# A change to a kernel

A Trainium2 kernel in Tile for eight cores. Each change is traced through the code before it is run; then its result is given, and at the end why.

## The inputs

From the reference program:

~~~python
kernel_name = 'mk_macaron_d1_jaxref_r8_1eaaf5'
_drawn_inputs = setup_float32
def setup_float32(seed: int=0):
    np.random.seed(seed)
    _w = jnp.asarray
    def _L0_attn_setup():
        import jax, jax.numpy as jnp
        import numpy as np
        key = jax.random.key(0)
        ks = jax.random.split(key, 5)
        Bsz, T, d = (8, 256, 128)
        x = jax.random.normal(ks[0], (Bsz, T, d), dtype=jnp.float32)
        W_in = jax.random.normal(ks[1], (d, d), dtype=jnp.float32) * (1.0 / np.sqrt(d))
        b_in = jnp.zeros((d,), dtype=jnp.float32)
        log_A = -jnp.ones((d,), dtype=jnp.float32)
        B_vec = jax.random.normal(ks[2], (d,), dtype=jnp.float32) * 0.05
        C = jax.random.normal(ks[3], (d, d), dtype=jnp.float32) * 0.05
        D = jnp.zeros((d,), dtype=jnp.float32)
        return {'x': x, 'W_in': W_in, 'b_in': b_in, 'log_A': log_A, 'B_vec': B_vec, 'C': C, 'D': D}
    _L0_attn_in = _L0_attn_setup()
    def _L0_ffn_setup():
        import jax, jax.numpy as jnp
        import numpy as np
        NUM_EXPERTS = 8
        EXPERT_CAPACITY = 2.0
        key = jax.random.key(0)
        k1, k2, k3, k4 = jax.random.split(key, 4)
        B, T, C, H, E = (4, 512, 128, 512, NUM_EXPERTS)
        x = jax.random.normal(k1, (B, T, C), jnp.float32)
        gate_w = jax.random.normal(k2, (C, E), jnp.float32) * 0.02
        w1 = jax.random.normal(k3, (E, C, H), jnp.float32) * 0.02
        w2 = jax.random.normal(k4, (E, H, C), jnp.float32) * 0.02
        return {'x': x, 'gate_w': gate_w, 'w1': w1, 'w2': w2}
    _L0_ffn_in = _L0_ffn_setup()
    _d = {'L0_attn_x': _L0_attn_in['x'], 'L0_attn_W_in': _L0_attn_in['W_in'], 'L0_attn_b_in': _L0_attn_in['b_in'], 'L0_attn_log_A': _L0_attn_in['log_A'], 'L0_attn_B_vec': _L0_attn_in['B_vec'], 'L0_attn_C': _L0_attn_in['C'], 'L0_attn_D': _L0_attn_in['D'], 'L0_ffn_gate_w': _L0_ffn_in['gate_w'], 'L0_ffn_w1': _L0_ffn_in['w1'], 'L0_ffn_w2': _L0_ffn_in['w2']}
    _x0 = _d['L0_attn_x']
    _d['L0_attn_x'] = jax.random.normal(jax.random.fold_in(jax.random.key(0), 1), (16, 256, 128), dtype=_x0.dtype)
    del _x0
    return _d
def setup_float32(seed=0):
    import zlib
    import numpy as np
    out = dict(_drawn_inputs(seed))
    spreads = {'L0_attn_b_in': (0.0, 2.0), 'L0_attn_log_A': (-1.0, 0.6), 'L0_attn_D': (0.0, 0.1)}
    factors = {'L0_ffn_gate_w': 5.288, 'L0_ffn_w1': 4.719, 'L0_ffn_w2': 4.641}
    for name, (base, spread) in spreads.items():
        noise = np.random.default_rng([zlib.crc32(name.encode()), seed]).standard_normal(out[name].shape)
        drawn = base * np.exp(spread * noise) if base else spread * noise
        out[name] = jnp.asarray(drawn.astype(out[name].dtype))
    for name, factor in factors.items():
        out[name] = (out[name] * factor).astype(out[name].dtype)
    return out
def setup_inputs():
    return {k: jnp.asarray(v).astype(jnp.bfloat16) for k, v in setup_float32(0).items()}
~~~

## The kernel

This version passes the check below.

~~~python
import numpy as np
import ml_dtypes
from concourse import bass, mybir
from concourse.masks import make_identity
from concourse.libnrt import ArmIdentity, get_dma_mask_from_physical
F32 = mybir.dt.float32
BF16 = mybir.dt.bfloat16
ALU = mybir.AluOpType
ACT = mybir.ActivationFunctionType
AX = mybir.AxisListType
P = 128
E = 8
K = 64
H = 512
EPS = 1e-5
BIG = 256.0
ND = 2
W = P + E
def input_shard_spec():
    return {"L0_attn_x": (("core_a", "core_b", "hbm"), None, None)}
def _constants(nc):
    bf = ml_dtypes.bfloat16
    ident = np.eye(P, dtype=np.float32)
    strict = np.triu(np.ones((P, P), np.float32), 1)
    slots = np.broadcast_to(np.arange(K, dtype=np.float32) - BIG, (P, K))
    c2 = np.concatenate([strict, strict + ident, strict - BIG * ident, slots], 1).astype(bf)
    return nc.inline_tensor(c2, name="c2")
def kernel(tc, ins, outs):
    nc = tc.nc
    x_in = ins["L0_attn_x"]
    out = outs[0]
    c2_d = _constants(nc)
    arms = [ArmIdentity(k, n=512) for k in range(512)]
    at = {(k // 128, arm.logical): arm.pa for k, arm in enumerate(arms)}
    with (
        tc.tile_pool(name="const", bufs=1) as const,
        tc.tile_pool(name="work", bufs=2) as work,
        tc.tile_pool(name="small", bufs=2) as small,
        tc.tile_pool(name="hbuf", bufs=6) as hbuf,
        tc.tile_pool(name="hdense", bufs=ND) as hdense,
        tc.tile_pool(name="acc", bufs=1, space=bass.MemoryType.PSUM) as acc,
        tc.tile_pool(name="ps", bufs=6, space=bass.MemoryType.PSUM) as ps,
    ):
        def psum(shape, dt=F32):
            return ps.tile(shape, dt, name="t", tag="t")
        def warm(n, cols=256, after=None):
            w = psum([P, 512])
            for _ in range(n):
                mm = nc.tensor.matmul(w[:, 0:cols], lhsT=junk[:, 0:P], rhs=junk[:, 0:cols], start=True, stop=True)
                if after is not None:
                    tc.add_manual_dep(mm.ins, after.ins.name, mybir.DependencyInfo(
                        mybir.DependencyClass.Sync, mybir.DependencyReason.DATA), reason="pace")
        order = tc.manual_schedule(engines={
            mybir.EngineType.PE, mybir.EngineType.Activation, mybir.EngineType.DVE, mybir.EngineType.Pool})
        order.__enter__()
        xb = const.tile([P, 2, 2, P], BF16, name="xb")
        nc.sync.dma_start(out=xb[:], in_=x_in.rearrange("b (p j) c -> p b j c", j=2))
        gate_b = const.tile([P, E], BF16, name="gate_b")
        nc.scalar.dma_start(out=gate_b[:], in_=ins["L0_ffn_gate_w"][:, :])
        nc.scalar.preload_act_table_set("natural_log_exp_and_others")
        w1 = const.tile([P, E, H], BF16, name="w1")
        w2 = const.tile([P, E, 2, 2 * W], BF16, name="w2")
        w2t = const.tile([P, 1, E * H], BF16, name="w2t")
        def load_w1(lo, hi):
            nc.sync.dma_start(out=w1[:, lo:hi, :], in_=ins["L0_ffn_w1"][lo:hi].rearrange("e c h -> c e h"))
        def load_w2(lo, hi):
            nc.sync.dma_start(
                out=w2[:, lo:hi, :, E:2 * W - E].rearrange("p e q n -> p (e q) n"),
                in_=ins["L0_ffn_w2"][lo:hi].rearrange("e h c -> (e h) c").rearrange(
                    "(r p i) c -> p r (i c)", p=P, i=2))
        load_w1(0, ND)
        load_w2(0, ND)
        nc.sync.dma_start_transpose(out=w2t[:], in_=ins["L0_ffn_w2"].rearrange("e h c -> (e h) c"))
        c2 = const.tile([P, 3 * P + K], BF16, name="c2")
        nc.sync.dma_start(out=c2[:], in_=c2_d[:, :])
        load_w1(ND, E)
        load_w2(ND, E)
        win = const.tile([P, P], BF16, name="win")
        nc.sync.dma_start(out=win[:], in_=ins["L0_attn_W_in"][:, :])
        brow = const.tile([1, P], BF16, name="brow")
        nc.sync.dma_start(out=brow[:], in_=ins["L0_attn_b_in"].rearrange("(o p) -> o p", o=1))
        junk = const.tile([P, 512], BF16, name="junk")
        nc.vector.memset(junk[:], 0.0)
        ident_f = const.tile([P, P], F32, name="ident_f")
        make_identity(nc, ident_f[:])
        ident_t = const.tile([P, P], BF16, name="ident_t")
        nc.vector.tensor_copy(ident_t[:], ident_f[:])
        ident_b = ident_t[:]
        center_t = const.tile([P, P], BF16, name="center_t")
        nc.vector.tensor_scalar(out=center_t[:], in0=ident_f[:], scalar1=1.0 / P, scalar2=None, op0=ALU.subtract)
        center_b = center_t[:]
        strict_b = c2[:, 0:P]
        incl_b = c2[:, P:2 * P]
        self_b = c2[:, 2 * P:3 * P]
        slots_b = c2[:, 3 * P:3 * P + K]
        ones_b = const.tile([P, 256], BF16, name="ones_b")
        nc.gpsimd.memset(ones_b[:], 1.0)
        eps = const.tile([P, 1], F32, name="eps")
        nc.gpsimd.memset(eps[:], EPS)
        vec_b = const.tile([P, 3], BF16, name="vec_b")
        for i, n in enumerate(("L0_attn_log_A", "L0_attn_B_vec", "L0_attn_D")):
            nc.gpsimd.dma_start(out=vec_b[:, i:i + 1], in_=ins[n].rearrange("(p o) -> p o", o=1))
        cmat = const.tile([P, P], BF16, name="cmat")
        nc.gpsimd.dma_start(out=cmat[:], in_=ins["L0_attn_C"][:, :])
        every = const.tile([P, 7, 2, 256], BF16, name="every")
        xa = [acc.tile([P, 512], F32, name=f"xa{b}") for b in range(2)]
        xrow = [xa[b][:, 0:2 * (W + E)].rearrange("p (j n) -> p j n", j=2) for b in range(2)]
        xacc = [xrow[b][:, :, E:W] for b in range(2)]
        scores = [xrow[b][:, :, 0:E] for b in range(2)]
        chunks = [(j, b) for j in range(2) for b in range(2)]
        gate_f = const.tile([P, E], F32, name="gate_f")
        gate_hl = const.tile([P, 2, E], BF16, name="gate_hl")
        def slot(c):
            return 2 * (c % 2) + c // 2
        class Stats:
            def __init__(self):
                self.st = small.tile([P, 4, 6], F32, name="st")
                self.mv = small.tile([P, 4, 2], F32, name="mv")
                self.ln = small.tile([P, 4], F32, name="lnv")
                self.rstd = small.tile([P, 4], F32, name="rstd")
            def moments(self, chunk, cs, between=lambda: None):
                for c in cs:
                    nc.vector.bn_stats(out=self.st[:, slot(c), :], in_=chunk(*chunks[c]))
                between()
                for c in cs:
                    nc.vector.bn_aggr(out=self.mv[:, slot(c), :], in_=self.st[:, slot(c), :])
            def scale(self, cs):
                nc.scalar.activation(out=self.ln[:, cs], in_=self.mv[:, cs, 1], func=ACT.Ln, bias=eps[:, 0:1])
                nc.scalar.activation(out=self.rstd[:, cs], in_=self.ln[:, cs], func=ACT.Exp, scale=-0.5)
        def ffn(layer, done):
            stats = Stats()
            mx = small.tile([P, 4], F32, name="mx")
            mx_b = mx[:].rearrange("p (j b) -> p b j", j=2)
            z = small.tile([P, 4, E], F32, name="z")
            z_j = z[:].rearrange("p (j b) e -> p j b e", j=2)
            def top(b):
                nc.vector.tensor_reduce(out=mx_b[:, b], in_=scores[b], axis=AX.X, op=ALU.max)
            n, lo = (W + E, 0) if layer == 0 else (P, E)
            def w1_part(e, i):
                at_ = 256 * (i // 2) + i % 2
                return w1[:, e, at_:at_ + 255:2]
            def w2_part(e, i):
                if layer == 0:
                    at_ = W * (i % 2)
                    return slice(E * (i % 2), E * (i % 2) + W), w2[:, e, i // 2, at_:at_ + W]
                at_ = E + P * (i % 2)
                return slice(E, W), w2[:, e, i // 2, at_:at_ + P]
            if layer == 0:
                chunk = lambda j, b: xb[:, b, j, :]
                warm(8)
                g_ps = psum([P, E])
                xt_ps = [psum([P, 2, P], BF16), psum([P, 2, P], BF16)]
                for c, (j, b) in enumerate(chunks):
                    nc.tensor.transpose(xt_ps[j][:, b, :], chunk(j, b), ident_b)
                    if c == 1:
                        nc.tensor.matmul(g_ps[:], lhsT=center_b, rhs=gate_b[:], start=True, stop=True)
                for b in range(2):
                    for j in range(2):
                        nc.tensor.matmul(xacc[b][:, j, :], lhsT=ident_b, rhs=xb[:, b, j, :],
                                         start=j == 0, stop=True, skip_group_check=True)
                warm(1)
                xt = work.tile([P, 2, 2, P], BF16, name="xt0")
                nc.scalar.copy(gate_hl[:, 0, :], g_ps[:])
                nc.scalar.copy(xt[:, 0], xt_ps[0][:])
                nc.scalar.copy(xt[:, 1], xt_ps[1][:])
                stats.moments(chunk, range(4), lambda: nc.vector.tensor_tensor(
                    out=gate_hl[:, 1, :], in0=g_ps[:], in1=gate_hl[:, 0, :], op=ALU.subtract))
                stats.scale(slice(0, 4))
                nc.scalar.copy(gate_f[:], g_ps[:])
                for c, (j, b) in enumerate(chunks):
                    for i in range(2):
                        nc.tensor.matmul(xrow[b][:, j, 0:E], lhsT=xt[:, j, b, :], rhs=gate_hl[:, i, :],
                                         start=False, stop=i == 1, skip_group_check=True)
                warm(8)
            else:
                chunk = lambda j, b: xacc[b][:, j, :]
                for b in range(2):
                    stats.moments(chunk, (b, 2 + b))
                    stats.scale(slice(2 * b, 2 * b + 2))
                    top(b)
            mv, rstd = stats.mv, stats.rstd
            xnb = work.tile([P, 4, P], BF16, name="xnb")
            if layer == 1:
                nmr = small.tile([P, 2], F32, name="nmr")
                nc.gpsimd.tensor_tensor(out=nmr[:], in0=mv[:, 0:2, 0], in1=rstd[:, 0:2], op=ALU.mult)
                nc.gpsimd.tensor_scalar(out=nmr[:], in0=nmr[:], scalar1=-1.0, scalar2=None, op0=ALU.mult)
            def normalize(c):
                nc.vector.tensor_scalar(
                    out=xnb[:, c, :], in0=chunk(*chunks[c]), scalar1=mv[:, slot(c), 0:1],
                    scalar2=rstd[:, slot(c):slot(c) + 1], op0=ALU.subtract, op1=ALU.mult)
            def normalize_act(c):
                nc.scalar.activation(out=xnb[:, c, :], in_=chunk(*chunks[c]), func=ACT.Identity,
                                     bias=nmr[:, slot(c):slot(c) + 1], scale=rstd[:, slot(c):slot(c) + 1])
            if layer == 0:
                for b in range(2):
                    top(b)
            for b in range(2):
                nc.vector.tensor_tensor(
                    out=z[:].rearrange("p (j b) e -> p b j e", j=2)[:, b], in0=scores[b],
                    in1=mx_b[:, b].unsqueeze(2).to_broadcast([P, 2, E]), op=ALU.subtract)
            nc.vector.tensor_tensor(
                out=z_j, in0=z_j,
                in1=rstd[:].rearrange("p (b j) -> p j b", b=2).unsqueeze(3).to_broadcast([P, 2, 2, E]), op=ALU.mult)
            normalize(layer)
            if layer == 1:
                normalize_act(0)
            nc.scalar.activation(out=z[:], in_=z[:], func=ACT.Exp)
            if layer == 1:
                normalize_act(2)
            else:
                nc.scalar.activation(out=a_pos[:], in_=vec_b[:, 0:1], func=ACT.Exp)
            nc.scalar.preload_act_table_set("gelu_and_others")
            sm = small.tile([P, 4], F32, name="sm")
            nc.vector.tensor_reduce(out=sm[:], in_=z[:], axis=AX.X, op=ALU.add)
            nc.vector.reciprocal(out=sm[:], in_=sm[:])
            p = small.tile([P, 4, E], F32, name="p")
            nc.vector.tensor_tensor(
                out=p[:], in0=z[:], in1=sm[:].unsqueeze(2).to_broadcast([P, 4, E]), op=ALU.mult)
            for c in (1, 2) if layer == 0 else (3,):
                normalize(c)
            pb = small.tile([P, 4, E, 2], BF16, name="pb")
            nc.gpsimd.tensor_scalar(out=pb[:], in0=p[:].unsqueeze(3).to_broadcast([P, 4, E, 2]), scalar1=0.5,
                                    scalar2=None, op0=ALU.mult)
            pt_ps = psum([32, P])
            nc.tensor.transpose(pt_ps[:], p[:].rearrange("p c e -> p (c e)"), ident_f[:])
            pt = small.tile([32, P], F32, name="pt")
            v = small.tile([32, K + 1], F32, name="v")
            nc.gpsimd.memset(v[:, 0:1], BIG)
            xt = work.tile([P, 4, P], BF16, name="xnt")
            first = (0, 1, 2, 3) if layer == 0 else (1, 0, 2, 3)
            hd = [hdense.tile([P, 4, 4, P], BF16, name="hd") for _ in range(ND)]
            yd = [hdense.tile([P, 4, n], BF16, name="yd") for _ in range(ND)]
            def dense1(d, parts=range(4), lo_=0, hi_=4):
                for i in parts:
                    h_ps = psum([P, 4, P])
                    nc.tensor.matmul(h_ps[:, lo_:hi_].rearrange("p c k -> p (c k)"), lhsT=w1_part(d, i),
                                     rhs=xt[:, lo_:hi_].rearrange("p c k -> p (c k)"), start=True, stop=True)
                    nc.scalar.activation(out=hd[d][:, i, lo_:hi_], in_=h_ps[:, lo_:hi_], func=ACT.Gelu)
            def dense2(d, half):
                y_ps = psum([P, 2, W + E])
                for c in range(2):
                    for i in range(4):
                        w, rhs = w2_part(d, i)
                        nc.tensor.matmul(y_ps[:, c, w], lhsT=hd[d][:, i, 2 * half + c, :], rhs=rhs,
                                         start=i == 0, stop=i >= 2, skip_group_check=True)
                return y_ps
            for r in range(8):
                src = pt if r else pt_ps
                nc.vector.max(out=v[:, 8 * r + 1:8 * r + 9], in_=src[:])
                if r == 0 and layer == 0:
                    normalize(3)
                if r < 7:
                    nc.vector.match_replace(
                        out=pt[:], in_to_replace=v[:, 8 * r + 1:8 * r + 9], in_values=src[:], imm_value=-1.0)
            turned = []
            for c in range(4):
                if c % 2 == 0:
                    turned.append(psum([P, 2, P], BF16))
                nc.tensor.transpose(turned[c // 2][:, c % 2, :], xnb[:, first[c], :], ident_b)
            nc.scalar.copy(xt[:, 0:2], turned[0][:])
            for half in range(2):
                dense1(0, range(0, 2), 2 * half, 2 * half + 2)
                if half == 0:
                    nc.scalar.copy(xt[:, 2:4], turned[1][:])
                dense1(0, range(2, 4), 2 * half, 2 * half + 2)
            dense1(1, (0, 1))
            if layer == 0:
                products = gate_products()
                next(products)
                next(products)
                state_constants()
            dense1(1, (2, 3))
            slots = iter([(0, 0), (0, 1), (1, 0), (1, 1)])
            first_kept, last_kept = [], []
            def dense_piece(kept):
                piece = next(slots, None)
                if piece:
                    kept.append((*piece, dense2(*piece)))
            def keep(engine_copy, kept):
                for d, half, y_ps in kept:
                    engine_copy(yd[d][:, 2 * half:2 * half + 2], y_ps[:, :, lo:lo + n])
            dense_piece(first_kept)
            if layer == 1:
                dense_piece(first_kept)
                warm(4)
            vb = small.tile([32, K + 1], F32, name="vb")
            nc.vector.stream_shuffle(vb[:], v[:], [(i + 16) % 32 for i in range(32)])
            vm = small.tile([16, K + 1], F32, name="vm")
            nc.vector.tensor_tensor_scan(
                out=vm[:], data0=v[0:16, :], data1=vb[0:16, ::-1], initial=-1.0, op0=ALU.max, op1=ALU.min)
            thr = vm[:, K:K + 1]
            tb_ps = psum([P, 16])
            nc.tensor.matmul(tb_ps[:], lhsT=thr.to_broadcast([16, P]), rhs=ident_f[0:16, 0:16],
                             start=True, stop=True)
            keep(nc.vector.tensor_copy, first_kept[0:1])
            dense_piece(last_kept)
            mk = small.tile([P, 2, 2, 16], BF16, name="mk")
            p_j = p[:].rearrange("p (j b) e -> p j (b e)", j=2)
            for i, op in enumerate((ALU.is_gt, ALU.is_equal)):
                nc.vector.tensor_tensor(
                    out=mk[:, :, i, :], in0=p_j, in1=tb_ps[:].unsqueeze(1).to_broadcast([P, 2, 16]), op=op)
            pos_ps = psum([P, 2, 2, 16])
            for j in range(2):
                nc.tensor.matmul(pos_ps[:, j], lhsT=incl_b if j else self_b, rhs=mk[:, 0],
                                 start=j == 0, stop=False, skip_group_check=True)
                for jj in range(2):
                    nc.tensor.matmul(pos_ps[:, j, 1, :], lhsT=ones_b[:, 0:P], rhs=mk[:, jj, 0, :],
                                     start=False, stop=False, skip_group_check=True)
                nc.tensor.matmul(pos_ps[:, j], lhsT=self_b if j else strict_b, rhs=mk[:, 1],
                                 start=False, stop=True, skip_group_check=True)
            keep(nc.vector.tensor_copy, first_kept[1:2])
            dense_piece(last_kept)
            dense_piece(last_kept)
            keep(nc.scalar.copy, last_kept)
            pos = small.tile([P, 4, E, 2], BF16, name="pos")
            nc.vector.tensor_reduce(
                out=pos[:].rearrange("p (j b) e d -> p j (b e) d", j=2),
                in_=pos_ps[:].rearrange("p j g r -> p j r g").unsqueeze(3).to_broadcast([P, 2, 16, 2, 2]),
                axis=AX.X, op=ALU.min)
            s = work.tile([P, 4, 4, 2, K], BF16, name="s")
            xin = work.tile([P, E, 2, K], BF16, name="xin")
            st_sb = work.tile([P, 4, 4, P], BF16, name="st_sb")
            def paired(v):
                return v.rearrange("p c e (k d) -> p c e k d", d=2)
            def onehot(q):
                nc.vector.tensor_tensor(
                    out=paired(s[:, q]),
                    in0=slots_b.rearrange("p (k d) -> p k d", d=2).unsqueeze(1).unsqueeze(1)
                    .to_broadcast([P, 4, 2, K // 2, 2]),
                    in1=pos[:, :, 2 * q:2 * q + 2].unsqueeze(3).to_broadcast([P, 4, 2, K // 2, 2]),
                    op=ALU.is_equal)
            def gather(q):
                g_ps = psum([P, 2, 2, K])
                for b in range(2):
                    for j in range(2):
                        nc.tensor.matmul(g_ps[:, b], lhsT=xnb[:, 2 * j + b, :], rhs=s[:, q, 2 * j + b],
                                         start=j == 0, stop=j == 1)
                return g_ps
            def gathered(q, g_ps, copy=nc.scalar.copy):
                copy(
                    xin[:, 2 * q:2 * q + 2], g_ps[:].rearrange("p b e k -> p e b k"))
            sw = {}
            def weigh(q):
                sw[q] = hbuf.tile([P, 4, 2, K], BF16, name="sw")
                nc.vector.tensor_tensor(
                    out=paired(sw[q][:]), in0=paired(s[:, q]),
                    in1=pb[:, :, 2 * q:2 * q + 2].unsqueeze(3).to_broadcast([P, 4, 2, K // 2, 2]), op=ALU.mult)
            def transpose_s(q):
                if layer == 0:
                    nc.sync.dma_start_transpose(out=st_sb[:, q], in_=sw[q][:].rearrange("p c e k -> p (c e k)"))
                    return
                st_ps = psum([P, 4, P], BF16)
                for c in range(4):
                    nc.tensor.transpose(st_ps[:, c, :], sw[q][:, c].rearrange("p e k -> p (e k)"), ident_b)
                nc.vector.tensor_copy(st_sb[:, q], st_ps[:])
            hb = {}
            def ffn1(e):
                h_ps = psum([P, 4, P])
                for i in range(4):
                    nc.tensor.matmul(
                        h_ps[:, i, :], lhsT=w1_part(e, i), rhs=xin[:, e].rearrange("p b k -> p (b k)"),
                        start=True, stop=True)
                hb[e] = hbuf.tile([P, 4, P], BF16, name="hb")
                nc.scalar.activation(out=hb[e][:], in_=h_ps[:], func=ACT.Gelu)
            yb = {}
            def ffn2(q, b, copy):
                y_ps = psum([P, W + E])
                for i in range(4):
                    for e in (0, 1):
                        w, rhs = w2_part(2 * q + e, i)
                        nc.tensor.matmul(y_ps[K * e:K * e + K, w], lhsT=hb[2 * q + e][:, i, K * b:K * b + K],
                                         rhs=rhs, start=i == 0, stop=i >= 2, skip_group_check=True)
                yb[q, b] = hbuf.tile([P, n], BF16, name="yb")
                copy(yb[q, b][:], y_ps[:, lo:lo + n])
            def combine(q, b):
                for j in range(2):
                    nc.tensor.matmul(xrow[b][:, j, lo:lo + n], lhsT=st_sb[:, q, 2 * j + b, :], rhs=yb[q, b][:],
                                     start=False, stop=q == 3, skip_group_check=True)
            def weigh_dense():
                nc.gpsimd.tensor_scalar(
                    out=wd[:], in0=pos[:, :, 0:ND, 0], scalar1=K - BIG,
                    scalar2=None, op0=ALU.is_lt)
                nc.gpsimd.tensor_tensor(out=wd[:], in0=wd[:], in1=pb[:, :, 0:ND, 0], op=ALU.mult)
                for c in (0, 2, 1, 3):
                    j, b = chunks[c]
                    at_ = first.index(c)
                    nc.gpsimd.tensor_scalar(
                        out=part[:, b, j], in0=yd[0][:, at_, :], scalar1=wd[:, c, 0:1], scalar2=None, op0=ALU.mult)
            def sum_dense(b):
                for c in (b, 2 + b):
                    j = chunks[c][0]
                    nc.vector.scalar_tensor_tensor(
                        out=yds[:, b, j], in0=yd[1][:, first.index(c), :], scalar=wd[:, c, 1:2], in1=part[:, b, j],
                        op0=ALU.mult, op1=ALU.add)
            def combine_dense(b):
                for j in range(2):
                    nc.tensor.matmul(xrow[b][:, j, lo:lo + n], lhsT=ident_b, rhs=yds[:, b, j],
                                     start=False, stop=False, skip_group_check=True)
            wd = small.tile([P, 4, ND], F32, name="wd")
            part = work.tile([P, 2, 2, n], BF16, name="part")
            yds = work.tile([P, 2, 2, n], BF16, name="yds")
            weigh_dense()
            if layer == 1:
                warm(2)
            onehot(1)
            onehot(2)
            gathered(1, gather(1))
            onehot(3)
            gathered(2, gather(2))
            weigh(1)
            if layer == 0:
                transpose_s(1)
            weigh(2)
            gathered(3, gather(3), nc.vector.tensor_copy)
            if layer == 0:
                transpose_s(2)
                weigh(3)
                transpose_s(3)
            ffn1(2)
            ffn1(3)
            if layer == 1:
                transpose_s(1)
            ffn1(4)
            ffn1(5)
            if layer == 0:
                next(products)
            else:
                weigh(3)
                transpose_s(2)
            ffn1(6)
            ffn1(7)
            if layer == 0:
                nc.scalar.preload_act_table_set("natural_log_exp_and_others")
            else:
                sum_dense(0)
                transpose_s(3)
                sum_dense(1)
            if layer == 0:
                sum_dense(0)
                sum_dense(1)
                combine_dense(0)
            ffn2(1, 0, nc.vector.tensor_copy)
            ffn2(1, 1, nc.vector.tensor_copy)
            ffn2(2, 0, nc.vector.tensor_copy)
            if layer == 0:
                ffn2(2, 1, nc.vector.tensor_copy)
            ffn2(3, 0, nc.vector.tensor_copy)
            if layer == 0:
                ffn2(3, 1, nc.vector.tensor_copy)
            if layer == 0:
                next(products, None)
            combine(1, 0)
            combine(2, 0)
            if layer == 1:
                combine_dense(1)
            combine(3, 0)
            done(0, yds)
            if layer == 1:
                ffn2(2, 1, nc.scalar.copy)
                ffn2(3, 1, nc.scalar.copy)
            if layer == 0:
                combine_dense(1)
            for q in range(1, 4):
                combine(q, 1)
            done(1, yds)
        def gate_products():
            wg_ps = psum([P, E, 4, E])
            for e in range(E):
                for i in range(4):
                    at_ = H * e + 256 * (i // 2) + i % 2
                    nc.tensor.matmul(wg_ps[:, e, i, :], lhsT=w2t[:, 0, at_:at_ + 255:2], rhs=gate_hl[:, 0, :],
                                     start=True, stop=True)
            yield
            for i in range(2):
                nc.scalar.copy(
                    w2[:, :, :, 0:E] if i == 0 else w2[:, :, :, 2 * W - E:2 * W],
                    wg_ps[:].rearrange("p e (q i) g -> p i e q g", i=2)[:, i])
            yield
            ct_ps = psum([P, P], BF16)
            nc.tensor.transpose(ct_ps[:], cmat[:], ident_b)
            ct = work.tile([P, P], BF16, name="ct")
            nc.scalar.copy(ct[:], ct_ps[:])
            yield
            cg_ps = psum([P, E])
            for i in range(2):
                nc.tensor.matmul(cg_ps[:], lhsT=ct[:], rhs=gate_hl[:, i, :], start=i == 0, stop=i == 1)
            nc.scalar.activation(out=cb_f[:, 0:E], in_=cg_ps[:], func=ACT.Copy, scale=vec[:, 1:2])
        a_pos = const.tile([P, 1], F32, name="a_pos")
        vec = const.tile([P, 3], F32, name="vec")
        cb_f = const.tile([P, W], F32, name="cb_f")
        a_bc = const.tile([P, 256], F32, name="a_bc")
        diag_d = const.tile([P, W], BF16, name="diag_d")
        cb_hl = const.tile([P, 2, W], BF16, name="cb_hl")
        def state_constants():
            nc.gpsimd.tensor_copy(vec[:], vec_b[:])
            nc.gpsimd.memset(a_bc[:], 0.0)
            nc.gpsimd.tensor_scalar(out=a_bc[:], in0=a_bc[:], scalar1=a_pos[:, 0:1], scalar2=None, op0=ALU.subtract)
            nc.gpsimd.tensor_scalar(
                out=diag_d[:, E:W], in0=ident_b, scalar1=vec[:, 2:3], scalar2=None, op0=ALU.mult)
            nc.gpsimd.tensor_scalar(
                out=diag_d[:, 0:E], in0=gate_f[:], scalar1=vec[:, 2:3], scalar2=None, op0=ALU.mult)
            nc.gpsimd.tensor_scalar(
                out=cb_f[:, E:W], in0=cmat[:], scalar1=vec[:, 1:2], scalar2=None, op0=ALU.mult)
        stats = Stats()
        xn = work.tile([P, 2, 2, P], BF16, name="xn")
        def normalize(b, j):
            i = 2 * b + j
            nc.vector.tensor_scalar(
                out=xn[:, b, j, :], in0=xacc[b][:, j, :], scalar1=stats.mv[:, i, 0:1],
                scalar2=stats.rstd[:, i:i + 1], op0=ALU.subtract, op1=ALU.mult)
        gb = small.tile([P, 2, 2, E], F32, name="gb")
        def state_front(b, _):
            stats.moments(lambda j, b: xacc[b][:, j, :], (b, 2 + b))
            nc.scalar.copy(gb[:, b], xrow[b][:, :, W:W + E])
            stats.scale(slice(2 * b, 2 * b + 2))
            if b:
                for at_ in ((0, 0), (0, 1), (1, 0), (1, 1)):
                    normalize(*at_)
        ffn(0, state_front)
        nc.gpsimd.tensor_copy(cb_hl[:, 0, :], cb_f[:])
        nc.gpsimd.tensor_tensor(out=cb_hl[:, 1, :], in0=cb_f[:], in1=cb_hl[:, 0, :], op=ALU.subtract)
        nc.gpsimd.memset(every[:], 0.0)
        warm(3, 512)
        xt_ps = [psum([P, 2, P], BF16), psum([P, 2, P], BF16)]
        xt = work.tile([P, 2, 2, P], BF16, name="xtb")
        u_ps = [psum([P, 256]), psum([P, 256])]
        hs = work.tile([P, 2, P, 2], BF16, name="hs")
        for b in range(2):
            nc.tensor.matmul(u_ps[b][:], lhsT=brow[:], rhs=ones_b[0:1, :], start=True, stop=False)
        def turn(b):
            for j in range(2):
                nc.tensor.transpose(xt_ps[b][:, j, :], xn[:, b, j, :], ident_b)
            nc.scalar.copy(xt[:, b], xt_ps[b][:])
        def scan(b):
            nc.tensor.matmul(u_ps[b][:], lhsT=win[:], rhs=xt[:, b].rearrange("d j p -> d p j"),
                             start=False, stop=True)
            nc.vector.tensor_tensor_scan(
                out=hs[:, b].rearrange("s p j -> s (p j)"), data0=a_bc[:], data1=u_ps[b][:], initial=0.0,
                op0=ALU.mult, op1=ALU.add)
        def skip(b):
            for j in range(2):
                nc.tensor.matmul(xrow[b][:, j, 0:W], lhsT=xt[:, b, j, :], rhs=diag_d[:],
                                 start=False, stop=False, skip_group_check=True)
            nc.tensor.matmul(xrow[b][:, :, 0:E], lhsT=ident_f[:], rhs=gb[:, b],
                             start=False, stop=False, skip_group_check=True)
        def emit(b):
            for j in range(2):
                for i in range(2):
                    nc.tensor.matmul(xrow[b][:, j, 0:W], lhsT=hs[:, b, :, j], rhs=cb_hl[:, i, :],
                                     start=False, stop=i == 1, skip_group_check=True)
        turn(0)
        warm(2)
        turn(1)
        scan(0)
        skip(0)
        warm(1)
        scan(1)
        warm(2)
        emit(0)
        skip(1)
        emit(1)
        warm(18)
        mine = const.tile([P, 2, 2, P], BF16, name="mine")
        def finish(b, yds):
            if b:
                nc.scalar.copy(mine[:, b], xacc[b])
            else:
                nc.vector.tensor_tensor(out=mine[:, b], in0=xacc[b], in1=yds[:, b], op=ALU.add)
        ffn(1, finish)
        order.__exit__(None, None, None)
        with tc.collective(replica_groups=[list(range(8))], shared_outs=[every[:]], sems=4) as cc:
            for arm in tc.SwitchCoreId([mybir.EngineType.Pool]):
                node, rank = int(arm) // 128, arm.logical % 8
                root = at[node, arm.logical - rank]
                if rank:
                    for b in range(2):
                        cc.remote_dma(
                            every[:, rank - 1, b, :], mine[:, b].rearrange("p j c -> p (j c)"),
                            remote_sem=cc.sems[2 * b + rank // 4], pid=root.pnc, routing_id=root.rid,
                            dma_engine_mask=get_dma_mask_from_physical(arm.pa.phys, root.phys))
                else:
                    cc.wait_entry_barrier(synchronizes=[])
                    inc = [get_dma_mask_from_physical(at[node, arm.logical + r].phys, arm.pa.phys).bit_count()
                           for r in range(8)]
                    for b in range(2):
                        for far in range(2):
                            cc.wait_inc(cc.sems[2 * b + far], sum(inc[4:8] if far else inc[1:4]),
                                        acquire=[every[:, 3:7, b, :] if far else every[:, 0:3, b, :]])
        o = out.rearrange("(r b) (p j) c -> p r b (j c)", j=2, b=2)
        for b in range(2):
            (nc.scalar if b else nc.sync).dma_start(out=o[:, 0, b], in_=mine[:, b].rearrange("p j c -> p (j c)"))
        nc.sync.dma_start(out=o[:, 1:4, 0], in_=every[:, 0:3, 0, :])
        nc.scalar.dma_start(out=o[:, 4:8, 0], in_=every[:, 3:7, 0, :])
        nc.sync.dma_start(out=o[:, 1:4, 1], in_=every[:, 0:3, 1, :])
        nc.sync.dma_start(out=o[:, 4:8, 1], in_=every[:, 3:7, 1, :])
~~~

## The check

Each version is built for the chip and then run in the instruction-level simulator with its race detector on. The run must end, and the outputs must be finite and agree with the reference within bounds. A version can fail by a data race, a semaphore race, a deadlock, NaN or inf, wrong values, a read of memory that it has not written, or a refusal by the build. The simulator fills memory that was never written with NaN and refuses most reads of bytes that still belong to an earlier tile. Tile gives a tile its slot at its first write; tiles of one tag take their slots in the order in which the code first writes them, while other ready work may be reordered; a deadlock over slots is found when the kernel is built.

## Change 1, to the kernel above

~~~diff
--- before.py
+++ after.py
@@ -268,6 +268,7 @@
                 products = gate_products()
                 next(products)
                 next(products)
+                next(products)
                 state_constants()
             dense1(1, (2, 3))
             slots = iter([(0, 0), (0, 1), (1, 0), (1, 1)])
@@ -310,71 +311,70 @@
                                  start=False, stop=True, skip_group_check=True)
             keep(nc.vector.tensor_copy, first_kept[1:2])
             dense_piece(last_kept)
-            dense_piece(last_kept)
             keep(nc.scalar.copy, last_kept)
             pos = small.tile([P, 4, E, 2], BF16, name="pos")
             nc.vector.tensor_reduce(
                 out=pos[:].rearrange("p (j b) e d -> p j (b e) d", j=2),
                 in_=pos_ps[:].rearrange("p j g r -> p j r g").unsqueeze(3).to_broadcast([P, 2, 16, 2, 2]),
                 axis=AX.X, op=ALU.min)
-            s = work.tile([P, 4, 4, 2, K], BF16, name="s")
-            xin = work.tile([P, E, 2, K], BF16, name="xin")
-            st_sb = work.tile([P, 4, 4, P], BF16, name="st_sb")
-            def paired(v):
-                return v.rearrange("p c e (k d) -> p c e k d", d=2)
-            def onehot(q):
+            s = [work.tile([P, E - ND, 2, K], BF16, name=f"s{b}") for b in range(2)]
+            xin = work.tile([P, 4, 2, 2 * K], BF16, name="xin")
+            st_sb = work.tile([P, 2, 6, P], BF16, name="st_sb")
+            def onehot(b, lo, hi):
                 nc.vector.tensor_tensor(
-                    out=paired(s[:, q]),
+                    out=s[b][:, lo - ND:hi - ND].rearrange("p e j (k d) -> p e j k d", d=2),
                     in0=slots_b.rearrange("p (k d) -> p k d", d=2).unsqueeze(1).unsqueeze(1)
-                    .to_broadcast([P, 4, 2, K // 2, 2]),
-                    in1=pos[:, :, 2 * q:2 * q + 2].unsqueeze(3).to_broadcast([P, 4, 2, K // 2, 2]),
+                    .to_broadcast([P, hi - lo, 2, K // 2, 2]),
+                    in1=pos[:, b::2, lo:hi].rearrange("p j e d -> p e j d").unsqueeze(3)
+                    .to_broadcast([P, hi - lo, 2, K // 2, 2]),
                     op=ALU.is_equal)
-            def gather(q):
-                g_ps = psum([P, 2, 2, K])
-                for b in range(2):
-                    for j in range(2):
-                        nc.tensor.matmul(g_ps[:, b], lhsT=xnb[:, 2 * j + b, :], rhs=s[:, q, 2 * j + b],
-                                         start=j == 0, stop=j == 1)
-                return g_ps
-            def gathered(q, g_ps, copy=nc.scalar.copy):
-                copy(
-                    xin[:, 2 * q:2 * q + 2], g_ps[:].rearrange("p b e k -> p e b k"))
+            def gather(q, b):
+                g_ps = psum([P, 2, K])
+                for j in range(2):
+                    nc.tensor.matmul(
+                        g_ps[:], lhsT=xnb[:, 2 * j + b, :],
+                        rhs=s[b][:, 2 * q - ND:2 * q + 2 - ND, j], start=j == 0, stop=j == 1)
+                (nc.vector.tensor_copy if b else nc.scalar.copy)(
+                    xin[:, q, b], g_ps[:].rearrange("p e k -> p (e k)"))
             sw = {}
-            def weigh(q):
-                sw[q] = hbuf.tile([P, 4, 2, K], BF16, name="sw")
+            def weigh(b):
+                sw[b] = work.tile([P, 2, E - ND, K], BF16, name="sw")
                 nc.vector.tensor_tensor(
-                    out=paired(sw[q][:]), in0=paired(s[:, q]),
-                    in1=pb[:, :, 2 * q:2 * q + 2].unsqueeze(3).to_broadcast([P, 4, 2, K // 2, 2]), op=ALU.mult)
-            def transpose_s(q):
+                    out=sw[b][:].rearrange("p j e (k d) -> p j e k d", d=2),
+                    in0=s[b][:].rearrange("p e j (k d) -> p j e k d", d=2),
+                    in1=pb[:, b::2, ND:E].unsqueeze(3).to_broadcast([P, 2, E - ND, K // 2, 2]), op=ALU.mult)
+            def transpose_s(b):
                 if layer == 0:
-                    nc.sync.dma_start_transpose(out=st_sb[:, q], in_=sw[q][:].rearrange("p c e k -> p (c e k)"))
+                    nc.sync.dma_start_transpose(out=st_sb[:, b], in_=sw[b][:].rearrange("p j e k -> p (j e k)"))
                     return
-                st_ps = psum([P, 4, P], BF16)
-                for c in range(4):
-                    nc.tensor.transpose(st_ps[:, c, :], sw[q][:, c].rearrange("p e k -> p (e k)"), ident_b)
-                nc.vector.tensor_copy(st_sb[:, q], st_ps[:])
+                st_ps = psum([P, 6, P], BF16)
+                for j in range(2):
+                    for q in range(3):
+                        nc.tensor.transpose(st_ps[:, 3 * j + q, :],
+                                            sw[b][:, j, 2 * q:2 * q + 2].rearrange("p e k -> p (e k)"), ident_b)
+                nc.vector.tensor_copy(st_sb[:, b], st_ps[:])
             hb = {}
-            def ffn1(e):
-                h_ps = psum([P, 4, P])
-                for i in range(4):
-                    nc.tensor.matmul(
-                        h_ps[:, i, :], lhsT=w1_part(e, i), rhs=xin[:, e].rearrange("p b k -> p (b k)"),
-                        start=True, stop=True)
-                hb[e] = hbuf.tile([P, 4, P], BF16, name="hb")
-                nc.scalar.activation(out=hb[e][:], in_=h_ps[:], func=ACT.Gelu)
+            def ffn1(q, b):
+                h_ps = psum([P, 2, 4, K])
+                for e in range(2):
+                    for i in range(4):
+                        nc.tensor.matmul(h_ps[:, e, i, :], lhsT=w1_part(2 * q + e, i),
+                                         rhs=xin[:, q, b, K * e:K * e + K], start=True, stop=True)
+                hb[q, b] = hbuf.tile([P, 2, 4, K], BF16, name="hb")
+                nc.scalar.activation(out=hb[q, b][:], in_=h_ps[:], func=ACT.Gelu)
             yb = {}
             def ffn2(q, b, copy):
                 y_ps = psum([P, W + E])
                 for i in range(4):
                     for e in (0, 1):
                         w, rhs = w2_part(2 * q + e, i)
-                        nc.tensor.matmul(y_ps[K * e:K * e + K, w], lhsT=hb[2 * q + e][:, i, K * b:K * b + K],
+                        nc.tensor.matmul(y_ps[K * e:K * e + K, w], lhsT=hb[q, b][:, e, i, :],
                                          rhs=rhs, start=i == 0, stop=i >= 2, skip_group_check=True)
                 yb[q, b] = hbuf.tile([P, n], BF16, name="yb")
                 copy(yb[q, b][:], y_ps[:, lo:lo + n])
             def combine(q, b):
                 for j in range(2):
-                    nc.tensor.matmul(xrow[b][:, j, lo:lo + n], lhsT=st_sb[:, q, 2 * j + b, :], rhs=yb[q, b][:],
+                    nc.tensor.matmul(xrow[b][:, j, lo:lo + n], lhsT=st_sb[:, b, 3 * j + q - 1, :], rhs=yb[q, b][:],
                                      start=False, stop=q == 3, skip_group_check=True)
             def weigh_dense():
                 nc.gpsimd.tensor_scalar(
@@ -402,64 +402,55 @@
             weigh_dense()
             if layer == 1:
                 warm(2)
-            onehot(1)
-            onehot(2)
-            gathered(1, gather(1))
-            onehot(3)
-            gathered(2, gather(2))
+            dve, act = nc.vector.tensor_copy, nc.scalar.copy
+            onehot(0, 2, 4)
+            gather(1, 0)
+            onehot(0, 4, 8)
+            gather(2, 0)
+            gather(3, 0)
+            onehot(1, 2, 8)
+            ffn1(1, 0)
+            weigh(0)
+            gather(1, 1)
+            ffn1(2, 0)
+            if layer == 0:
+                transpose_s(0)
             weigh(1)
-            if layer == 0:
+            gather(2, 1)
+            ffn1(3, 0)
+            gather(3, 1)
+            ffn1(1, 1)
+            transpose_s(1 if layer == 0 else 0)
+            if layer == 0:
+                del last_kept[:]
+                dense_piece(last_kept)
+                keep(nc.vector.tensor_copy, last_kept)
+            ffn1(2, 1)
+            sum_dense(0)
+            if layer == 0:
+                sum_dense(1)
+            ffn1(3, 1)
+            if layer == 0:
+                nc.scalar.preload_act_table_set("natural_log_exp_and_others")
+            ffn2(1, 0, dve)
+            ffn2(2, 0, dve)
+            ffn2(3, 0, dve)
+            ffn2(1, 1, dve)
+            if layer == 0:
+                next(products, None)
+                combine_dense(0)
+            else:
                 transpose_s(1)
-            weigh(2)
-            gathered(3, gather(3), nc.vector.tensor_copy)
-            if layer == 0:
-                transpose_s(2)
-                weigh(3)
-                transpose_s(3)
-            ffn1(2)
-            ffn1(3)
+                sum_dense(1)
+            for q in range(1, 4):
+                combine(q, 0)
             if layer == 1:
-                transpose_s(1)
-            ffn1(4)
-            ffn1(5)
-            if layer == 0:
-                next(products)
-            else:
-                weigh(3)
-                transpose_s(2)
-            ffn1(6)
-            ffn1(7)
-            if layer == 0:
-                nc.scalar.preload_act_table_set("natural_log_exp_and_others")
-            else:
-                sum_dense(0)
-                transpose_s(3)
-                sum_dense(1)
-            if layer == 0:
-                sum_dense(0)
-                sum_dense(1)
-                combine_dense(0)
-            ffn2(1, 0, nc.vector.tensor_copy)
-            ffn2(1, 1, nc.vector.tensor_copy)
-            ffn2(2, 0, nc.vector.tensor_copy)
-            if layer == 0:
-                ffn2(2, 1, nc.vector.tensor_copy)
-            ffn2(3, 0, nc.vector.tensor_copy)
-            if layer == 0:
-                ffn2(3, 1, nc.vector.tensor_copy)
-            if layer == 0:
-                next(products, None)
-            combine(1, 0)
-            combine(2, 0)
-            if layer == 1:
-                combine_dense(1)
-            combine(3, 0)
-            done(0, yds)
-            if layer == 1:
-                ffn2(2, 1, nc.scalar.copy)
-                ffn2(3, 1, nc.scalar.copy)
-            if layer == 0:
-                combine_dense(1)
+                done(0, yds)
+            ffn2(2, 1, act if layer else dve)
+            ffn2(3, 1, act if layer else dve)
+            if layer == 0:
+                done(0, yds)
+            combine_dense(1)
             for q in range(1, 4):
                 combine(q, 1)
             done(1, yds)
~~~

### Trace

1. The diff, hunk by hunk.
   - A third `next(products)` is added before `state_constants()`: `ct_ps` (PSUM tag "t"), tile `ct`.
   - One of the trailing `dense_piece(last_kept)` calls goes.
   - `s` becomes two tiles `s0`/`s1` [P,6,2,K]. `xin` becomes [P,4,2,2K] and `st_sb` [P,2,6,P].
   - `onehot`, `gather`, `weigh`, `transpose_s` are indexed by batch b. `gathered` and `paired` go. `sw` moves from `hbuf` (6) to `work` (2).
   - `ffn1(q, b)` fills `h_ps` [P,2,4,K], and `hb` is keyed (q,b). `ffn2` and `combine` take the new indices.
   - The tail sequence is rewritten, with a late `dense_piece` in layer 0.

2. Generator stages. Stage 3 transposes `cmat` and copies to `ct`; `cmat` is loaded by an earlier gpsimd DMA that the tile dependency covers. Stage 4 still runs at `next(products, None)` and reads `vec[:, 1:2]`, written in `state_constants()`, which now lies between stages 3 and 4. The old tail's third `next(products)` is removed, so the total stays four and `cb_f[:, 0:E]` is still written before `cb_hl` reads it.

3. Does any dense piece get lost? The iterator holds (0,0), (0,1), (1,0), (1,1). In layer 0, `first_kept` takes (0,0), and the two remaining calls take (0,1) and (1,0), copied by `keep(nc.scalar.copy, last_kept)`. Later `del last_kept[:]` empties the list and (1,1) is taken and kept on DVE. In layer 1 two go to `first_kept` and two to `last_kept`, so the deleted call would have returned None. `weigh_dense` reads only `yd[0]`, complete in both layers by then. `sum_dense(0)` reads `yd[1]`, and its call in layer 0 follows the late keep. All halves are written before they are read.

4. `onehot(b, lo, hi)`. For (0,2,4): out is `s[0][:, 0:2]`, viewed [P,2,2,32,2]. `pos[:, 0::2, 2:4]` gives chunks 0 and 2, that is j=0,1 for b=0, since c = 2j+b. After the swap to e, j its steps are 2, 32, 0, 1: four free dimensions. The old `in1` had steps 16, 2, 0, 1, also four that do not merge, so the pattern depth does not grow. (0,4,8) fills 2:6, and (1,2,8) fills all of `s1`. The parameter `lo` shadows the outer one only inside this function, leaving `ffn2` and `combine` with their own.

5. `gather`. For q=1 the rhs is `s[b][:, 0:2, j]` [P,2,64], q=3 takes 4:6; out `g_ps` is [P,2,64], two matmuls with start on j=0. Each read slice has been written: `gather(1, 0)` after (0,2,4), `gather(2, 0)` and `gather(3, 0)` after (0,4,8), the b=1 ones after (1,2,8). The copy to `xin[:, q, b]` is 128 wide on both sides, on ACT or DVE, both able to read PSUM. `xin[:, 0]` is never written; `ffn1` uses q=1..3 only, so it is never read either.

6. `ffn1`. `h_ps` is 2·4·64 = 512 fp32 = 2048 bytes, exactly one bank. Eight matmuls each use start=True. Could a later start spoil an earlier output? The Trainium skill's PSUM page says start clears bits and not data, and no region here is accumulated, so all eight results survive. `rhs=xin[:, q, b, K*e:K*e+K]` is expert 2q+e, as `w1_part(2 * q + e, i)`. `ffn2` reads `hb[q, b][:, e, i, :]`, [128,64], with `w2_part(2 * q + e, i)`: the pairing is consistent.

7. `weigh` and the transposed blocks. `sw[b]` is [P,2,6,K], flat index 384j + 64(e−2) + k. Block number is 3j + (e−2)//2 = 3j + q − 1, which `combine` reads. The row inside a block is 64·(e mod 2)+k, matching `yb` partition K·e+k. `in0` reads `s[b]` as j, e, k, d with steps 64, 128, 2, 1, matching its e, j layout. `pb[:, b::2, ND:E]` selects the same chunks and experts.

8. `transpose_s`. Layer 0: the DMA takes [128,768] bf16 into [128,6,128], issued from sync, destination offset 1536 bytes per b. The DMA page asks for a HWDGE issuer, 2-byte data, partitions a multiple of 16 and 32-byte alignment; 1536 is 48·32. Both transposes are on one queue. Layer 1: `st_ps` is 6·128·2 = 1536 bytes, inside a bank; each PE transpose writes an aligned 256-byte run, and the DVE copy reads all six.

9. Slots. `hb`: six tiles per layer, in the order (1,0) to (3,0), (1,1) to (3,1), against six buffers; layer 1 reuses after layer 0's `ffn2`, which precedes it. `yb`: six likewise. `sw`: two per layer in two buffers, and layer 1 waits for the DMA reads that end before layer 0's combines. PSUM tag "t": every new tile (`ct_ps`, `g_ps`, `h_ps`, late `y_ps`, `st_ps`) has its reader issued directly after its writers, so the six slots never need a release that comes later in program order. No cycle forms. SBUF shrinks: `s` from 8192 to 6144 bytes, `st_sb` and `sw` also down.

10. Tail, layer 0. All six `ffn1` precede the table preload, so no Gelu runs under the other set. `combine_dense(0)` and q=1..3 for b=0 precede `done(0, yds)`; the `yb` for b=0 come from three `ffn2` calls before. For b=1, `ffn2(1, 1, dve)`, then (2,1) and (3,1), `combine_dense(1)`, combines, `done(1, yds)`: complete. The DVE copies and statistics do not wait on anything issued later.

11. Tail, layer 1. `transpose_s(0)` follows `weigh(0)`; `transpose_s(1)` precedes every `combine(q, 1)`. `sum_dense(0)` precedes `done(0, yds)`, where `finish` adds `yds[:, 0]` to `xacc[0]`. `sum_dense(1)` precedes `combine_dense(1)`. Each dense contribution enters once per batch. PE writes to bank `xa1` while DVE reads `xa0` are separate tiles in separate banks.

12. Weighing. No suspicion reached a failure. The riskiest new access is the 768-column DMA transpose read back as `st_sb[:, b, 3 * j + q - 1, :]`; the line `sw[b][:].rearrange("p j e k -> p (j e k)")` fixes the same block order. The forecast is a pass, the remaining doubt being a builder limit on the six-block transpose or on operand patterns.

Verdict before the run: it passes the check (chance of passing: 85 in 100).

### Result

The version passed the check.

## Why change 1 passed

A near version read memory that it had not written, or went out of bounds:

~~~text
concourse.bass_interp.WorkerFailure: Worker process crashed during simulation: 1 (exit code 1), 2 (exit code 1), 3 (exit code 1), 4 (exit code 1), 5 (exit code 1), 6 (exit code 1), 7 (exit code 1), 8 (exit code 1)
Worker 1 raised RuntimeError: Attempt to read data for sbuf tensor cb_f_164 (id: 27) accessed memory that's partially uninitialized
(The other workers' errors are in this exception's `raised`, and on stderr.)
~~~

From that version to this one (the hunks that bear on the fault; 4 others are left out):

~~~diff
--- before.py
+++ after.py
@@ -435,13 +438,17 @@
             ffn2(1, 1, dve)
             if layer == 0:
+                next(products, None)
                 combine_dense(0)
             else:
                 transpose_s(1)
+                sum_dense(1)
             for q in range(1, 4):
                 combine(q, 0)
-            done(0, yds)
+            if layer == 1:
+                done(0, yds)
             ffn2(2, 1, act if layer else dve)
             ffn2(3, 1, act if layer else dve)
-            sum_dense(1)
+            if layer == 0:
+                done(0, yds)
             combine_dense(1)
             for q in range(1, 4):
~~~

It holds because `cb_f` is filled in full before it is read. `gate_products()` has three `yield` lines, so it needs four calls. The last call runs the code after the third `yield`, which ends in `nc.scalar.activation(out=cb_f[:, 0:E], ...)`. Of `cb_f`, `state_constants()` writes only the columns `E:W`. After `ffn(0, state_front)`, `nc.gpsimd.tensor_copy(cb_hl[:, 0, :], cb_f[:])` reads all W = 136 columns.

The change moves the third call ahead of `state_constants()` and takes the old tail out, so the fourth could easily have gone missing. The new tail keeps it: `next(products, None)` in the layer 0 branch, after `ffn2(1, 1, dve)`. `vec`, which that last stage needs, is written in `state_constants()` before it.

The near version's run shows what this line prevents. The line was missing from the same branch, and the message names `cb_f_164` as "partially uninitialized", which fits 8 unwritten columns beside 128 written ones. That the `tensor_copy` was the reading instruction is likely; the message does not name it. The deciding rule, that a version can fail by a read of never-written bytes, comes from the check and the message. The other lines of the printed hunk do not touch `cb_f`; the four hunks left out are not shown.

The trace in hindsight. The forecast was right. Step 2 decided it: it counted four stages, placed `state_constants()` between the third and fourth, and named `cb_f[:, 0:E]` as written before `cb_hl` reads it, which is the write that the near version lacked. Step 12 called the 768-column transpose the riskiest access; the near version failed at the generator instead. The result settles step 12's doubts in the build and simulator: the six-block transpose and the operand patterns are accepted. A chip run is not run.

To carry over. When a change moves the calls that step a Python generator emitting instructions, count the calls against its `yield` lines plus one, and check that the last stage's output is written before its first whole-tile read.
